# A change to a kernel

A Trainium2 kernel in raw Bass. Each change is traced through the code before it is run; then its result is given, and at the end why.

## The inputs

From the reference program:

~~~python
kernel_name = 'mk_seq_postln_d1_jaxref_r4_e1f632'
~~~

The reference program's inputs, by name, type and shape:

~~~text
L0_attn_X: float32 [8, 1024, 256]
L0_attn_W_Q: float32 [256, 256]
L0_attn_W_K: float32 [256, 256]
L0_attn_W_V: float32 [256, 256]
L0_ffn_w_gate: float32 [704, 256]
L0_ffn_w_up: float32 [704, 256]
L0_ffn_w_down: float32 [256, 704]
~~~

## The kernel

This version passes the check below. Parts that the changes do not touch are left out, as marked.

~~~python
from contextlib import ExitStack
import concourse.bass as bass
from concourse import mybir
F32 = mybir.dt.float32
F32R = mybir.dt.float32r
I32 = mybir.dt.int32
ALU = mybir.AluOpType
ACT = mybir.ActivationFunctionType
AX_X = mybir.AxisListType.X
NB = 8
L = 1024
D = 256
F = 704
P = 128
QB = 16
NT = L // P
TILES = NB * NT
DH = D // P
CW = 512
FC = 6
# ... lines 21 to 23 left out
GAMMA = 0.9
# ... lines 25 to 32 left out
X_STEP = {1: 0, 5: 1}
# ... lines 34 to 37 left out
class Batch:
    def __init__(self, b, reg=None):
        self.b, self.reg = b, reg
    def lin(self, k, c):
        return k * self.b + c if self.reg is None else self.reg * k + (k + c)
    def odd(self, plus=0):
        return (self.b + plus) % 2 if self.reg is None else (self.reg + (1 + plus)) % 2
    def has_next(self):
        return self.reg is not None or 0 <= self.b < NB - 1
class Tile:
    def __init__(self, batch, j, lag):
        self.batch, self.off, self.lag = batch, j - lag, lag
        self.slot = (j - lag) % NT
    def n(self, k=1, c=0):
        return self.batch.lin(NT * k, k * self.off + c)
    def ok(self):
        return self.batch.reg is not None or 0 <= NT * self.batch.b + self.off < TILES
# ... lines 55 to 62 stand in the diff
        def sb(name, shape, dt=F32):
            return ctx.enter_context(nc.sbuf_tensor(name, shape, dt))
        def ps(name, shape):
            return ctx.enter_context(nc.psum_tensor(name, shape, F32))
        def sem(name):
            return ctx.enter_context(nc.semaphore(name))
        wqkv_h = sb("wqkv_h", [P, DH, 3 * D], F32R)
        wqkv_l = sb("wqkv_l", [P, DH, 3 * D], F32R)
# ... lines 71 to 74 left out
        k_h = sb("k_h", [P, 2 * DH * L], F32R)
        k_l = sb("k_l", [P, 2 * DH * L], F32R)
        v_h = sb("v_h", [P, 2 * NT * D], F32R)
        v_l = sb("v_l", [P, 2 * NT * D], F32R)
        q_h = sb("q_h", [P, 2, DH, CW], F32R)
        q_l = sb("q_l", [P, 2, DH, CW], F32R)
        xt_h = sb("xt_h", [P, DH, CW], F32R)
        xt_l = sb("xt_l", [P, DH, CW], F32R)
        pt_h = sb("pt_h", [P, NT, P], F32R)
        pt_l = sb("pt_l", [P, NT, P], F32R)
        xqt_h = sb("xqt_h", [P, DH, P], F32R)
        xqt_l = sb("xqt_l", [P, DH, P], F32R)
        ht_h = sb("ht_h", [P, FC, P], F32R)
        ht_l = sb("ht_l", [P, FC, P], F32R)
# ... lines 89 to 95 stand in the diff
        rot_b = sb("rot_b", [P, 2, CW])
        r1 = sb("r1", [P, D])
        x1 = sb("x1", [P, 4, D])
# ... lines 99 to 120 left out
        ps_s = ps("ps_s", [P, 2, CW])
        ps_t = ps("ps_t", [P, 2, 4, P])
        ps_g = ps("ps_g", [P, 2, CW])
# ... lines 124 to 135 stand in the diff
        pt_done = sem("pt_done")
        o_done = sem("o_done")
        xqt_done = sem("xqt_done")
# ... lines 139 to 145 stand in the diff
        wt_done = sem("wt_done")
        exp_done = sem("exp_done")
        pth_done = sem("pth_done")
        xqth_done = sem("xqth_done")
        hth_done = sem("hth_done")
        xth_done = sem("xth_done")
        tanh_done = sem("tanh_done")
        kqh_done = sem("kqh_done")
# ... lines 154 to 156 left out
        wqkvh_done = sem("wqkvh_done")
# ... lines 158 to 160 left out
        ptl_done = sem("ptl_done")
# ... lines 162 to 193 left out
        xtl_done = sem("xtl_done")
        vl_done = sem("vl_done")
        rotmul_done = sem("rotmul_done")
        wqkvl_done = sem("wqkvl_done")
# ... lines 198 to 201 left out
        rot_done = sem("rot_done")
        kql_done = sem("kql_done")
# ... lines 204 to 230 left out
        def values_chunk(batch, j):
            return V_STEP.get(j) if batch.has_next() else None
        def projecting(batch, j):
            return rotation(batch, j) is not None or values_chunk(batch, j) is not None
        WR = FC + 2
        WG = FC + 3
        x1_flat = x1[:].rearrange("p a n -> p (a n)")
# ... lines 238 to 243 stand in the diff
        def w_rows(n):
            return LAST if n == FC - 1 else P
        def w_values(n):
            return w_buffers[n][0:w_rows(n), 0:2 * D if n < FC else F]
        def w_magnitude(n):
            return w_magnitudes[n % 2][0:w_rows(n), 0:2 * D if n < FC else F]
        def w_scale(n):
            return w_scales[n % 3][0:w_rows(n), :, 0:(2 * D if n < FC else F) // QB]
        def w_bank(g):
            return (ps_o if g < 5 and g % 2 == 0 else ps_y)[:].rearrange("p (a n) -> p a n", a=4)
        def w_bank_free(g):
# ... lines 255 to 266 stand in the diff
                return dram[bass.ds(tile.n(), 1)].rearrange("o p d -> (o p) d")
            def load_weights(n):
                if n in w_load_after:
                    sp.wait_ge(wt_done, w_load_after[n])
                if n < FC:
                    for g, w in enumerate((wg, wu)):
                        sp.dma_start(w_values(n)[:, g * D:(g + 1) * D], w[n * P:n * P + w_rows(n), :])\
                            .then_inc(w_arrived[n], 16)
                else:
# ... lines 276 to 293 stand in the diff
                t = Tile(batch, j, 0)
                if t.ok():
# ... lines 296 to 304 stand in the diff
                if j == 5 and batch.has_next():
                    wait(sp, rotmul_done, batch.lin(8, 8 + 4))
                    sp.dma_start(rope_t[:], rope[1]).then_inc(rope_in, 16)
                t = Tile(batch, j, LAG)
                if t.ok():
                    wait(sp, y2_done, t.n(1, 1))
                    sp.dma_start(tile_of(out_tiles, t), yout[:]).then_inc(out_stored, 16)
            def after_step(j):
                if j == 0:
                    for n in range(FC, WR):
                        load_weights(n)
            run_batches(sp, step, after_step)
# ... lines 317 to 328 stand in the diff
                for i, src in enumerate(sources):
# ... lines 330 to 338 stand in the diff
                    product(ps_g[:, m, :],
                            [(wqkv_h[:, a, cols], wqkv_l[:, a, cols], xt_h[:, a, :], xt_l[:, a, :])
                             for a in range(DH)], done if m == 1 else None)
            def values(bank):
                for n in range(4):
                    rows = slice(n * P, (n + 1) * P)
                    product(bank[:, n // 2, (n % 2) * D:(n % 2 + 1) * D],
                            [(xt_h[:, a, rows], xt_l[:, a, rows], wqkv_h[:, a, 2 * D:], wqkv_l[:, a, 2 * D:])
                             for a in range(DH)], v_done if n == 3 else None)
            def weight_transposes(g):
                if g < FC:
                    pe.wait_ge(wquant_done, g + 1)
                    sources = [w_values(g)[:, m * P:(m + 1) * P] for m in range(4)]
                else:
                    pe.wait_ge(wquant_done, WR)
                    sources = [h[:, a, c * P:(c + 1) * P] for c in (2 * (g - FC), 2 * (g - FC) + 1) for a in range(2)]
# ... lines 355 to 382 stand in the diff
                cols = slice((j % 4) * P, (j % 4 + 1) * P)
                product(ps_s[:, kc, :],
                        [(q_h[:, j // 4, a, cols], q_l[:, j // 4, a, cols], key(k_h, a, kc), key(k_l, a, kc))
                         for a in range(DH)], s_done if kc == 1 else None)
            def gate_up(r):
                for g in range(2):
                    cols = slice(r * FH, (r + 1) * FH)
                    product(ps_g[:, g, 0:FH],
                            [(xqt_h[:, a, :], xqt_l[:, a, :], wgu_h[:, a, g, cols], wgu_l[:, a, g, cols])
                             for a in range(DH)], gu_done if g == 1 else None)
            def step(batch, j):
# ... lines 394 to 401 stand in the diff
                rot, c_v = rotation(batch, j), values_chunk(batch, j)
                if now.ok():
                    wait(pe, kql_done, batch.lin(4, 3 + j // 4))
# ... lines 405 to 408 left out
                if rot is not None or c_v is not None:
                    wait(pe, h_done, dn.n(2, 2))
                    if not dn.ok():
                        pe.wait_ge(rotmul_done, 6)
                        pe.wait_ge(vl_done, 2)
# ... lines 414 to 431 stand in the diff
                    if isinstance(gu.n(), int) and gu.n() == 0:
                        pe.wait_ge(wtl_done, WG)
# ... lines 434 to 448 stand in the diff
                    if rot is not None:
                        wait(pe, rotmul_done, batch.lin(8, 8 * rot[2] + 2 * rot[3] + 2))
                    if c_v is not None:
                        wait(pe, vl_done, batch.lin(2, 2 + c_v + 1))
                    gate_up(0)
                if fin.ok():
# ... lines 455 to 458 left out
                    product(ps_y[:, 0:D], [(ht_h[:, n, :], ht_l[:, n, :], wd_h[:, n, :], wd_l[:, n, :])
                                           for n in range(FC)], y_done)
                if dn.ok():
# ... lines 462 to 469 stand in the diff
                    wait(pe, h_done, gu.n(2, 1))
                    gate_up(1)
            def after_step(j):
                for g in {0: (3, 4), 1: range(5, WG)}.get(j, ()):
                    weight_transposes(g)
# ... lines 475 to 493 stand in the diff
                if n >= 2:
                    act.wait_ge(wgrid_done, n - 1)
                nc.scalar.activation(w_magnitude(n), w_values(n), ACT.Abs, scale=MAGIC).then_inc(wabs_done, 1)
            def weight_high(g):
                act.wait_ge(wt_done, g + 1)
                if g < FC:
                    r = w_rows(g)
                    dst = wgu_h[:, :, :, g * P:g * P + r].rearrange("p a g n -> p g a n")
                    src = w_bank(g).rearrange("p (g a) n -> p g a n", g=2)[:, :, :, 0:r]
                else:
                    m = g - FC
# ... lines 505 to 524 stand in the diff
            act.wait_ge(v_done, 1)
# ... lines 526 to 543 stand in the diff
                def tanh(tile, r):
                    wait(act, gu_done, tile.n(2, r + 1))
# ... lines 546 to 548 left out
                    nc.scalar.activation(th[:, r, :], ps_g[:, 0, 0:FH], ACT.Tanh, scale=0.5).then_inc(tanh_done, 1)
                if dn.ok():
                    tanh(dn, 1)
                if prev.ok():
                    wait(act, o_done, prev.n())
                    for g in range(2):
                        wait(act, pt_done, prev.n(2, g + 1))
                        nc.scalar.copy(pt_h[:, 4 * g:4 * g + 4, :], ps_t[:, g]).then_inc(pth_done, 1)
# ... lines 557 to 561 left out
                def high_of_turned():
                    which, c, on, n = turned
                    wait(act, rot_done, batch.lin(8, 8 * on + 2 * n + 2))
                    wait(act, s_done, batch.lin(NT, 4 if which == 0 and on else 0))
# ... lines 566 to 576 left out
                if c is not None:
                    wait(act, v_done, batch.lin(2, 2 + c + 1))
                    wait(act, o_done, batch.lin(NT, 0))
                    v_high(batch.odd(1), c)
                def x1_high():
                    if gu.ok():
                        wait(act, xqt_done, gu.n(1, 1))
                        wait(act, gu_done, gu.n(2, 0))
                        nc.scalar.copy(xqt_h[:], ps_xqt).then_inc(xqth_done, 1)
# ... lines 586 to 590 left out
                def exponential():
                    if now.ok():
# ... lines 593 to 595 left out
                        if j == 0 and batch.b == 0 and batch.reg is None:
                            act.wait_ge(wqkvl_done, 2)
                        nc.scalar.activation(prob[:], ps_s[:].rearrange("p a n -> p (a n)"), ACT.Exp,
                                             bias=nmax[:, now.slot % 2:now.slot % 2 + 1], scale=1.0,
                                             accum_out=esum[:, now.slot % 2:now.slot % 2 + 1])\
                            .then_inc(exp_done, 1)
                if j in X_STEP and batch.has_next():
# ... lines 603 to 611 stand in the diff
                if gu.ok():
                    tanh(gu, 0)
# ... lines 614 to 620 left out
                if dn.ok():
                    wait(act, y_done, dn.n())
                    wait(act, ht_done, dn.n(2, 1))
                    nc.scalar.copy(ht_h[:, 0:4, :], ps_t[:, 0]).then_inc(hth_done, 1)
                    wait(act, ht_done, dn.n(2, 2))
                    nc.scalar.copy(ht_h[:, 4:FC, :], ps_t[:, 1, 0:2]).then_inc(hth_done, 1)
            def after_step(j):
                if j == 0:
                    weight_high(3)
                    weight_high(4)
                    for n in range(5, WR):
                        weight_magnitude(n)
                elif j == 1:
                    for g in range(5, WG):
                        weight_high(g)
            run_batches(act, step, after_step)
        @block.vector
        def _(dve):
            tt = nc.vector.tensor_tensor
# ... lines 640 to 657 stand in the diff
            def block_scales(sc, done, sign=1):
                nc.vector.tensor_scalar(sc[:, 1, :], sc[:, 2, :], TIES_DOWN / 6.0, MIN_SCALE, ALU.mult, ALU.max)
                nc.vector.tensor_scalar(sc[:, 0, :], sc[:, 2, :], sign / 6.0, sign * MIN_SCALE, ALU.mult,
# ... lines 661 to 664 left out
            def probs_low(tile, g):
                wait(dve, pth_done, tile.n(2, g + 1))
                tt(pt_l[:, 4 * g:4 * g + 4, :], ps_t[:, g], pt_h[:, 4 * g:4 * g + 4, :].bitcast(F32),
                   ALU.subtract).then_inc(ptl_done, 1)
            def h_low(tile, g):
                lo, n = ((0, 4), (4, 2))[g]
                wait(dve, hth_done, tile.n(2, g + 1))
                tt(ht_l[:, lo:lo + n, :], ps_t[:, g, 0:n], ht_h[:, lo:lo + n, :].bitcast(F32),
                   ALU.subtract).then_inc(htl_done, 1)
            def magic(e, done):
                nc.vector.tensor_scalar(e, e, SUBNORMAL, MAGIC, ALU.max, ALU.mult).then_inc(done, 1)
            def weight_units(rounds):
                for n in rounds:
                    dve.wait_ge(w_arrived[n], 32 if n < FC else 16)
# ... lines 679 to 687 left out
                for n in rounds:
                    v, sc = w_values(n), w_scale(n)
                    dve.wait_ge(hinv_done, n + 1)
                    tt(blocks(v), blocks(v), sc[:, 1, :].unsqueeze(2).to_broadcast([v.shape[0], sc.shape[2], QB]),
                       ALU.mult).then_inc(wn_done, 1)
            def weight_grid(rounds):
                for n in rounds:
                    dve.wait_ge(wabs_done, n + 1)
                    stt(out=w_values(n), in0=w_magnitude(n), scalar=FLOOR, in1=w_values(n), op0=ALU.max,
                        op1=ALU.add).then_inc(wshift_done, 1)
                for n in rounds:
                    dve.wait_ge(wshift_done, n + 1)
                    stt(out=w_values(n), in0=w_magnitude(n), scalar=FLOOR, in1=w_values(n), op0=ALU.max,
                        op1=ALU.subtract).then_inc(wgrid_done, 1)
            def weight_low(g):
                dve.wait_ge(wth_done, g + 1)
                if g < FC:
                    r = w_rows(g)
                    dst = wgu_l[:, :, :, g * P:g * P + r].rearrange("p a g n -> p g a n")
                    hi = wgu_h[:, :, :, g * P:g * P + r].rearrange("p a g n -> p g a n")
                    src = w_bank(g).rearrange("p (g a) n -> p g a n", g=2)[:, :, :, 0:r]
                else:
                    m = g - FC
                    dst = wd_l[:, 2 * m:2 * m + 2, :].rearrange("p c (a n) -> p c a n", a=2)
# ... lines 712 to 755 stand in the diff
                now, prev, gu, dn, fin, end = (Tile(batch, j, lag) for lag in range(6))
                rot, c_v = rotation(batch, j), values_chunk(batch, j)
                def silu(tile, r):
                    wait(dve, tanh_done, tile.n(2, r + 1))
                    stt(out=th[:, r, :], in0=th[:, r, :], scalar=1.0, in1=ps_g[:, 0, 0:FH],
                        op0=ALU.add, op1=ALU.mult).then_inc(silu_done, 1)
# ... lines 762 to 765 left out
                    stt(out=h[:, tile.slot % 2, r * FH:(r + 1) * FH], in0=th[:, r, :], scalar=0.5,
                        in1=ps_g[:, 1, 0:FH], op0=ALU.mult, op1=ALU.mult).then_inc(h_done, 1)
# ... lines 768 to 770 left out
                def h_max():
                    if dn.ok():
                        wait(dve, h_done, dn.n(2, 2))
                        wait(dve, hq_done, dn.n())
                        block_max(hv, hsc, hmax_done)
                def h_scales():
                    if dn.ok():
                        wait(dve, hmax_done, dn.n(1, WR + 1))
                        block_scales(hsc, hscale_done)
                def h_reciprocals():
                    if dn.ok():
                        wait(dve, hscale_done, dn.n(1, WR + 1))
                        reciprocals(hsc, hinv_done)
# ... lines 784 to 788 left out
                def x_grid():
                    if gu.ok():
                        wait(dve, xshift_done, gu.n(1, 1))
                        stt(out=xv[:], in0=xe[:], scalar=FLOOR, in1=xv[:], op0=ALU.max, op1=ALU.subtract)\
                            .then_inc(xgrid_done, 1)
                def xqt_low():
# ... lines 795 to 805 stand in the diff
                        nc.vector.reciprocal(rinv[:], esum[:, prev.slot % 2:prev.slot % 2 + 1])\
                            .then_inc(rinv_done, 1)
# ... lines 808 to 817 left out
                def h_shift():
                    if dn.ok():
                        wait(dve, hmagic_done, dn.n(1, 1))
                        tt(hv, hv, he[:], ALU.add).then_inc(hshift_done, 1)
                if projecting(batch, j):
# ... lines 823 to 831 left out
                    if rot is not None:
                        which, c, on, n = rot
                        wait(dve, rope_in, batch.lin(32, 32 * on + 16 * (c + 1)))
                        wait(dve, k_done if which else q_done, batch.lin(2, 2 * on + c + 1))
                        wait(dve, kql_done, batch.lin(4, 4 * on + n))
# ... lines 837 to 840 left out
                    else:
                        wait(dve, vh_done, batch.lin(2, 2 + c_v + 1))
                        v_low(batch.odd(1), c_v)
                        xqt_low()
                        h_magic()
                    h_shift()
# ... lines 847 to 869 stand in the diff
                    wait(dve, o_done, prev.n(1, 1))
                    stt(out=r1[:], in0=ps_o[:, 0:D], scalar=rinv[:, 0:1], in1=xres[:],
                        op0=ALU.mult, op1=ALU.add).then_inc(r1_done, 1)
# ... lines 873 to 879 left out
                if prev.ok():
# ... lines 881 to 883 left out
                    nc.vector.tensor_scalar(ve1[:], mv1[:, 1:2], EPS, None, ALU.add).then_inc(ve1_done, 1)
                if gu.ok():
                    silu(gu, 0)
                if prev.ok():
                    wait(dve, rs1_done, prev.n(1, 1))
                    nc.vector.tensor_scalar(x1[:, prev.slot % 4, :], r1[:], mv1[:, 0:1], rs1[:, 0:1],
                                            ALU.subtract, ALU.mult).then_inc(x1_done, 1)
                if fin.ok():
                    wait(dve, y_done, fin.n(1, 1))
                    wait(dve, y2_done, fin.n())
                    tt(r2[:], ps_y[:, 0:D], x1[:, fin.slot % 4, :], ALU.add).then_inc(r2_done, 1)
# ... lines 895 to 915 left out
                if fin.ok():
                    wait(dve, mv2_done, fin.n(1, 1))
                    wait(dve, rs2_done, fin.n())
                    nc.vector.tensor_scalar(ve2[:], mv2[:, 1:2], EPS, None, ALU.add).then_inc(ve2_done, 1)
            def after_step(j):
# ... lines 921 to 927 left out
                elif j == 1:
                    for g in range(5, WG):
                        weight_low(g)
            run_batches(dve, step, after_step)
        @block.gpsimd
        def _(pool):
# ... lines 934 to 951 stand in the diff
                n = src.shape[1] // QB
                return tt(blocks(dst), blocks(src), sc[:, which, :].unsqueeze(2).to_broadcast([P, n, QB]), ALU.mult)
            def weight_values(n):
                pool.wait_ge(wgrid_done, n + 1)
# ... lines 956 to 978 stand in the diff
                now, prev, gu, dn, fin = (Tile(batch, j, lag) for lag in range(5))
                rot = rotation(batch, j)
                turned = rotation(batch, j - 1)
                hv = h[:, dn.slot % 2, 0:F]
                def h_units():
                    if dn.ok():
                        wait(pool, hinv_done, dn.n(1, WR + 1))
                        times_scale(hv, hv, hsc, 1).then_inc(hn_done, 1)
# ... lines 987 to 990 left out
                def low_of_turned():
                    which, c, on, n = turned
                    wait(pool, kqh_done, batch.lin(4, 4 * on + n + 1))
                    rotated_low(which, batch.odd(on), c)
                if projecting(batch, j):
                    if turned is not None:
                        rotate_odd()
                    h_units()
                    x_quantised()
                    if turned is not None:
# ... lines 1001 to 1009 stand in the diff
                if dn.ok():
                    wait(pool, hgrid_done, dn.n(1, 1))
                    times_scale(hv, hv, hsc, 0).then_inc(hq_done, 1)
                if prev.ok():
                    wait(pool, ve1_done, prev.n(1, 1))
                    wait(pool, x1_done, prev.n())
                    tt(rs1[:], ve1[:], mhalf[:], ALU.pow).then_inc(rs1_done, 1)
                if now.ok():
                    wait(pool, exp_done, now.n(1, 1))
                    lo = L - P - P * j
                    tt(prob[:], prob[:], decay_t[:, lo:lo + L], ALU.mult).then_inc(decayed, 1)
# ... lines 1021 to 1024 left out
                if fin.ok():
                    wait(pool, ve2_done, fin.n(1, 1))
                    wait(pool, y2_done, fin.n())
                    tt(rs2[:], ve2[:], mhalf[:], ALU.pow).then_inc(rs2_done, 1)
# ... lines 1029 to 1037 left out
def tables():
# ... lines 1039 to 1042 left out
    decay = np.power(f(GAMMA), np.abs(p - c + (L - P)).astype(f)).astype(f)
# ... lines 1044 to 1051 left out
    rope = np.stack([cos * scale, sin * scale, cos * down, sin * down], 0).astype(f)
    rope = rope.reshape(4, 2, CW, half).transpose(1, 3, 0, 2)
    return decay, np.ascontiguousarray(rope), np.eye(P, dtype=f)
def kernel(L0_attn_X, L0_attn_W_Q, L0_attn_W_K, L0_attn_W_V, L0_ffn_w_gate, L0_ffn_w_up, L0_ffn_w_down):
    import numpy as np
    import concourse.bacc as bacc
    from concourse.bass_utils import run_bass_kernel_spmd
    def even_then_odd(w):
        w = np.asarray(w)
        return np.ascontiguousarray(np.concatenate([w[:, 0::2], w[:, 1::2]], axis=1))
# ... lines 1062 to 1067 stand in the diff
        "w_gate": np.ascontiguousarray(L0_ffn_w_gate),
        "w_up": np.ascontiguousarray(L0_ffn_w_up),
        "w_down": np.ascontiguousarray(L0_ffn_w_down),
        "decay": decay,
        "rope": rope,
# ... lines 1073 to 1081 left out
~~~

## The check

Each version is built for the chip and then run in the instruction-level simulator with its race detector on. The run must end, and the outputs must be finite and agree with the reference within bounds. A version can fail by a data race, a semaphore race, a deadlock, NaN or inf, wrong values, a read of memory that it has not written, or a refusal by the build. The simulator fills memory that was never written with NaN and refuses most reads of bytes that still belong to an earlier tile.

## Change 1, to the kernel above

~~~diff
--- before.py
+++ after.py
@@ -55,8 +55,8 @@
 def wait(eng, sem, value):
     if not isinstance(value, int) or value > 0:
         eng.wait_ge(sem, value)
-def build(nc, x, wq, wk, wv, wg, wu, wd, decay, rope, ident_in, out):
-    x_pairs = x.rearrange("b (n a p) d -> (b n) p a d", a=2, p=P)
+def build(nc, x, xt, wq, wk, wv, wg, wu, wd, decay, rope, ident_in, out):
+    x_chunks = xt.rearrange("q (a p) n -> q p a n", p=P)
     x_tiles = x.rearrange("b (n p) d -> (b n) p d", p=P)
     out_tiles = out.rearrange("b (n p) d -> (b n) p d", p=P)
     with ExitStack() as ctx:
@@ -89,7 +89,7 @@
         ident = sb("ident_sb", [P, P])
         decay_t = sb("decay_t", [P, DTW])
         rope_t = sb("rope_t", [P, 4, CW])
-        xin = sb("xin", [P, 2, 2, D])
+        xin = sb("xin", [P, DH, CW])
         xres = sb("xres", [P, D])
         prob = sb("prob", [P, L])
         rot_a = sb("rot_a", [P, 2, CW])
@@ -124,12 +124,12 @@
         ps_o = ps("ps_o", [P, CW])
         ps_y = ps("ps_y", [P, CW])
         ps_xqt = ps_y[:, D:2 * D].rearrange("p (h n) -> p h n", h=DH)
-        xin_in = [sem("xin_in0"), sem("xin_in1")]
+        xin_in = sem("xin_in")
         xres_in = sem("xres_in")
         rope_in = sem("rope_in")
         ident_arrived = sem("ident_arrived")
         decay_arrived = sem("decay_arrived")
-        wqkv_arrived = sem("wqkv_arrived")
+        wqkv_arrived = [sem("wk_arrived"), sem("wq_arrived"), sem("wv_arrived")]
         w_arrived = [sem("w_arrived%d" % n) for n in range(FC + 2)]
         out_stored = sem("out_stored")
         s_done = sem("s_done")
@@ -139,7 +139,6 @@
         gu_done = sem("gu_done")
         ht_done = sem("ht_done")
         y_done = sem("y_done")
-        xt_done = sem("xt_done")
         k_done = sem("k_done")
         q_done = sem("q_done")
         v_done = sem("v_done")
@@ -238,6 +237,8 @@
         th_flat = th[:].rearrange("p a n -> p (a n)")
         w_buffers = [decay_t[:, 0:2 * D], decay_t[:, 2 * D:4 * D], x1_flat[:, 0:2 * D], h[:, 0, 0:F], h[:, 1, 0:F],
                      x1_flat[:, 2 * D:4 * D], h[:, 0, 0:F], h[:, 1, 0:F]]
+        rot_buffers = (rot_a[:], rot_b[:])
+        rot_borrowed = (prob[:].rearrange("p (a n) -> p a n", a=2), h[:, :, 0:CW])
         w_load_after = {FC: 4, FC + 1: 5}
         w_magnitudes = [he[:], th_flat]
         w_scales = [hsc[:]] + [t[:, 0:3 * (F // QB)].rearrange("p (a n) -> p a n", a=3) for t in (r2, yout)]
@@ -255,12 +256,12 @@
             return g if g > 5 else g - 1
         @block.sync
         def _(sp):
-            def load_pair(pair_q, at, value_sem):
-                sp.dma_start(xin[:, pair_q % 2], at).then_inc(value_sem, 16)
-            def pair_src(batch, q):
+            def load_chunk(batch, q):
                 if batch.reg is None:
-                    return x_pairs[batch.lin(4, q)]
-                return x_pairs[bass.ds(batch.lin(4, q), 1)].rearrange("o p a d -> (o p) a d")
+                    src = x_chunks[batch.lin(2, q)]
+                else:
+                    src = x_chunks[bass.ds(batch.lin(2, q), 1)].rearrange("o p a n -> (o p) a n")
+                sp.dma_start(xin[:], src).then_inc(xin_in, 16)
             def tile_of(dram, tile):
                 if tile.batch.reg is None:
                     return dram[tile.n()]
@@ -276,18 +277,19 @@
                     a = n - FC
                     sp.dma_start(w_values(n), wd[a * P:(a + 1) * P, :]).then_inc(w_arrived[n], 16)
             sp.dma_start(ident[:], ident_in).then_inc(ident_arrived, 16)
-            load_pair(0, x_pairs[0], xin_in[0])
-            load_pair(1, x_pairs[1], xin_in[1])
+            load_chunk(Batch(0), 0)
             sp.dma_start(rope_t[:], rope[0]).then_inc(rope_in, 16)
             load_weights(0)
             load_weights(1)
-            for q in range(2, 4):
-                sp.wait_ge(xt_done, q - 1)
-                load_pair(q, x_pairs[q], xin_in[q % 2])
-            for n in range(2, FC):
-                load_weights(n)
+            sp.wait_ge(xtl_done, 1)
+            load_chunk(Batch(0), 1)
+            load_weights(2)
+            load_weights(5)
             sp.wait_ge(rotmul_done, 4)
             sp.dma_start(rope_t[:], rope[1]).then_inc(rope_in, 16)
+            sp.wait_ge(rot_done, 4)
+            load_weights(3)
+            load_weights(4)
             sp.wait_ge(wt_done, 2)
             sp.dma_start(decay_t[:], decay).then_inc(decay_arrived, 16)
             def step(batch, j):
@@ -296,9 +298,8 @@
                     wait(sp, r1_done, t.n())
                     sp.dma_start(xres[:], tile_of(x_tiles, t)).then_inc(xres_in, 16)
                 if j in (0, 2) and batch.has_next():
-                    for q in (j, j + 1):
-                        wait(sp, xt_done, batch.lin(4, 4 + q - 1))
-                        load_pair(q, pair_src(batch, 4 + q), xin_in[q % 2])
+                    wait(sp, xtl_done, batch.lin(2, 2 + j // 2))
+                    load_chunk(batch, 2 + j // 2)
                 if j == 1 and batch.has_next():
                     wait(sp, rotmul_done, batch.lin(8, 8))
                     sp.dma_start(rope_t[:], rope[0]).then_inc(rope_in, 16)
@@ -317,12 +318,12 @@
             sp.wait_ge(out_stored, 16 * TILES)
         @block.tensor
         def _(pe):
-            def product(dst, terms, last_inc):
+            def product(dst, terms, last_inc, start=True, stop=True):
                 n = len(terms)
                 for i, (a_h, a_l, b_h, b_l) in enumerate(terms):
-                    pe.matmul(dst, a_h, b_h, start=(i == 0), stop=False)
+                    pe.matmul(dst, a_h, b_h, start=(start and i == 0), stop=False)
                     pe.matmul(dst, a_h, b_l, start=False, stop=False)
-                    mm = pe.matmul(dst, a_l, b_h, start=False, stop=(i == n - 1))
+                    mm = pe.matmul(dst, a_l, b_h, start=False, stop=(stop and i == n - 1))
                 if last_inc is not None:
                     mm.then_inc(last_inc, 1)
             def transposes(dst, sources, done):
@@ -330,9 +331,6 @@
                     r = src.shape[0]
                     mm = pe.transpose(dst[:, i, 0:r], src, ident[0:r, 0:r])
                 mm.then_inc(done, 1)
-            def x_transposes(q):
-                transposes(ps_t[:, q % 2], [xin[:, q % 2, a, hh * P:(hh + 1) * P] for hh in range(DH) for a in range(2)],
-                           xt_done)
             def project(which, done):
                 for m in range(2):
                     cols = slice(which * D + m * P, which * D + (m + 1) * P)
@@ -355,28 +353,21 @@
                 if w_bank_free(g) > 0:
                     pe.wait_ge(wtl_done, w_bank_free(g))
                 transposes(w_bank(g), sources, wt_done)
-            pe.wait_ge(ident_arrived, 16)
-            for q in range(2):
-                pe.wait_ge(xin_in[q], 16)
-                x_transposes(q)
             pe.wait_ge(wqkvl_done, 1)
-            pe.wait_ge(xtl_done, 2)
+            pe.wait_ge(xtl_done, 1)
             project(1, k_done)
-            pe.wait_ge(wqkvl_done, 2)
+            pe.wait_ge(wqkvl_done, 3)
             values(ps_s)
             pe.wait_ge(rotmul_done, 2)
             project(0, q_done)
-            for q in range(2, 4):
-                pe.wait_ge(xin_in[q % 2], 32)
-                x_transposes(q)
-            pe.wait_ge(xtl_done, 4)
+            pe.wait_ge(xtl_done, 2)
             pe.wait_ge(vl_done, 1)
             values(ps_s)
-            weight_transposes(0)
-            weight_transposes(1)
             pe.wait_ge(rotmul_done, 4)
             project(1, k_done)
-            weight_transposes(2)
+            pe.wait_ge(ident_arrived, 16)
+            for g in range(3):
+                weight_transposes(g)
             def scores(batch, j, kc):
                 def key(t, a, kc):
                     return t[:, bass.ds(batch.odd() * (DH * L) + (a * L + kc * CW), CW)]
@@ -394,8 +385,6 @@
                 now, prev, gu, dn, fin = (Tile(batch, j, lag) for lag in range(5))
                 if prev.ok():
                     wait(pe, decayed, prev.n(1, 1))
-                    if j - 1 in X_STEP and batch.has_next():
-                        wait(pe, xtl_done, batch.lin(4, 4 + 2 * X_STEP[j - 1] + 2))
                     for g in range(2):
                         wait(pe, htl_done, fin.n(2, g + 1))
                         transposes(ps_t[:, g], [prob[:, n * P:(n + 1) * P] for n in range(4 * g, 4 * g + 4)], pt_done)
@@ -414,18 +403,13 @@
                         wait(pe, rotmul_done, 8 if j else 6)
                 if rot is not None:
                     which, c, on, _ = rot
-                    wait(pe, xtl_done, batch.lin(4, 4 * on + 2 * c + 2))
+                    wait(pe, xtl_done, batch.lin(2, 2 * on + c + 1))
                     project(which, k_done if which else q_done)
                 if c_v is not None:
-                    wait(pe, xtl_done, batch.lin(4, 4 + 2 * c_v + 2))
+                    wait(pe, xtl_done, batch.lin(2, 2 + c_v + 1))
                     values(ps_g)
                 if now.ok():
                     scores(batch, j, 1)
-                if j in X_STEP and batch.has_next():
-                    for q in (2 * X_STEP[j], 2 * X_STEP[j] + 1):
-                        wait(pe, ptl_done, prev.n(2, q % 2 + 1))
-                        wait(pe, xin_in[q % 2], batch.lin(32, 32 + 16 * (q // 2 + 1)))
-                        x_transposes(q)
                 if gu.ok():
                     wait(pe, xq_done, gu.n(1, 1))
                     wait(pe, r2_done, fin.n())
@@ -434,15 +418,18 @@
                     transposes(ps_xqt, [xv[:, a * P:(a + 1) * P] for a in range(DH)], xqt_done)
                 if prev.ok():
                     vb = -1 if j == 0 else 0
-                    wait(pe, ptl_done, prev.n(2, 2))
+                    wait(pe, ptl_done, prev.n(2, 1))
                     wait(pe, vl_done, batch.lin(2, 2 * vb + 2))
                     wait(pe, r1_done, prev.n())
                     if isinstance(prev.n(), int) and prev.n() == 0:
                         pe.wait_ge(wtl_done, 5)
                     def val(t, n):
                         return t[:, bass.ds(batch.odd(vb) * (NT * D) + n * D, D)]
-                    product(ps_o[:, 0:D], [(pt_h[:, n, :], pt_l[:, n, :], val(v_h, n), val(v_l, n))
-                                           for n in range(NT)], o_done)
+                    def over_keys(tiles):
+                        return [(pt_h[:, n, :], pt_l[:, n, :], val(v_h, n), val(v_l, n)) for n in tiles]
+                    product(ps_o[:, 0:D], over_keys(range(NT // 2)), None, stop=False)
+                    wait(pe, ptl_done, prev.n(2, 2))
+                    product(ps_o[:, 0:D], over_keys(range(NT // 2, NT)), o_done, start=False)
                 if gu.ok():
                     wait(pe, xqtl_done, gu.n(1, 1))
                     wait(pe, h_done, gu.n(2, 0))
@@ -462,8 +449,6 @@
                     wait(pe, hq_done, dn.n(1, 1))
                     if prev.ok():
                         wait(pe, ptl_done, prev.n(2, 2))
-                    if j in X_STEP and batch.has_next():
-                        wait(pe, xtl_done, batch.lin(4, 4 + 2 * X_STEP[j] + 2))
                     transposes(ps_t[:, 0], [h[:, dn.slot % 2, n * P:(n + 1) * P] for n in range(4)], ht_done)
                     transposes(ps_t[:, 1], [h[:, dn.slot % 2, n * P:(n + 1) * P] for n in range(4, FC)], ht_done)
                 if gu.ok():
@@ -475,19 +460,18 @@
             run_batches(pe, step, after_step)
         @block.scalar
         def _(act):
-            def xt_high(q):
-                dst = xt_h[:, :, (q % 2) * D:(q % 2 + 1) * D].rearrange("p h (a n) -> p h a n", a=2)
-                nc.scalar.copy(dst, ps_t[:, q % 2].rearrange("p (h a) n -> p h a n", h=DH)).then_inc(xth_done, 1)
+            def xt_high():
+                nc.scalar.copy(xt_h[:], xin[:]).then_inc(xth_done, 1)
             def v_high(odd, c):
                 nc.scalar.copy(v_h[:, bass.ds(odd * (NT * D) + c * 4 * D, 4 * D)],
                                ps_g[:].rearrange("p a n -> p (a n)")).then_inc(vh_done, 1)
-            def rotated_high(which, odd, c):
+            def rotated_high(which, odd, c, src=rot_buffers[0]):
                 if which:
                     for a in range(DH):
                         ins = nc.scalar.copy(k_h[:, bass.ds(odd * (DH * L) + (a * L + c * CW), CW)],
-                                             rot_a[:, a, :])
+                                             src[:, a, :])
                 else:
-                    ins = nc.scalar.copy(q_h[:, c], rot_a[:])
+                    ins = nc.scalar.copy(q_h[:, c], src)
                 ins.then_inc(kqh_done, 1)
             def weight_magnitude(n):
                 act.wait_ge(wn_done, n + 1)
@@ -505,20 +489,20 @@
                     dst = wd_h[:, 2 * m:2 * m + 2, :].rearrange("p c (a n) -> p c a n", a=2)
                     src = w_bank(g).rearrange("p (c a) n -> p c a n", c=2)
                 nc.scalar.copy(dst, src).then_inc(wth_done, 1)
-            def first_rotated(n, which, c):
+            def first_rotated(n, which, c, src=rot_buffers[0]):
                 act.wait_ge(rot_done, 2 * n)
-                rotated_high(which, 0, c)
+                rotated_high(which, 0, c, src)
             for n, (w, dst) in enumerate(((wk, prob[:, 0:2 * D]), (wq, prob[:, 2 * D:4 * D]),
                                           (wv, th_flat[:, 0:2 * D]))):
                 act.dma_start(dst.rearrange("p (a n) -> p a n", a=DH), w.rearrange("(a p) n -> p a n", p=P))\
-                    .then_inc(wqkv_arrived, 16)
-            act.wait_ge(wqkv_arrived, 48)
-            for dst, src in ((wqkv_h[:, :, D:2 * D], prob[:, 0:2 * D]), (wqkv_h[:, :, 0:D], prob[:, 2 * D:4 * D]),
-                             (wqkv_h[:, :, 2 * D:], th_flat[:, 0:2 * D])):
-                act.copy(dst, src.rearrange("p (a n) -> p a n", a=DH)).then_inc(wqkvh_done, 1)
-            for q in range(2):
-                act.wait_ge(xt_done, q + 1)
-                xt_high(q)
+                    .then_inc(wqkv_arrived[n], 16)
+            for n, (src, at) in enumerate(((prob[:, 0:2 * D], slice(D, 2 * D)), (prob[:, 2 * D:4 * D], slice(0, D)),
+                                           (th_flat[:, 0:2 * D], slice(2 * D, 3 * D)))):
+                act.wait_ge(wqkv_arrived[n], 16)
+                act.copy(wqkv_h[:, :, at], src.rearrange("p (a n) -> p a n", a=DH)).then_inc(wqkvh_done, 1)
+                if n == 0:
+                    act.wait_ge(xin_in, 16)
+                    xt_high()
             weight_magnitude(0)
             act.wait_ge(wqkvl_done, 3)
             weight_magnitude(1)
@@ -526,18 +510,17 @@
             nc.scalar.copy(v_h[:, 0:4 * D], ps_s[:].rearrange("p a n -> p (a n)")).then_inc(vh_done, 1)
             first_rotated(1, 1, 0)
             act.wait_ge(q_done, 1)
-            for q in range(2, 4):
-                act.wait_ge(xt_done, q + 1)
-                xt_high(q)
-            weight_magnitude(2)
+            act.wait_ge(xin_in, 32)
+            xt_high()
+            first_rotated(2, 0, 0, rot_borrowed[0])
             act.wait_ge(v_done, 2)
             nc.scalar.copy(v_h[:, 4 * D:8 * D], ps_s[:].rearrange("p a n -> p (a n)")).then_inc(vh_done, 1)
+            weight_magnitude(2)
             weight_high(0)
             weight_high(1)
-            first_rotated(2, 0, 0)
+            first_rotated(3, 1, 1)
+            weight_high(2)
             weight_magnitude(3)
-            weight_high(2)
-            first_rotated(3, 1, 1)
             weight_magnitude(4)
             def step(batch, j):
                 now, prev, gu, dn, _, end = (Tile(batch, j, lag) for lag in range(6))
@@ -603,9 +586,8 @@
                     c = X_STEP[j]
                     wait(act, q_done, batch.lin(2, 2 + c))
                     wait(act, v_done, batch.lin(2, 2 + c))
-                    for q in (2 * c, 2 * c + 1):
-                        wait(act, xt_done, batch.lin(4, 4 + q + 1))
-                        xt_high(q)
+                    wait(act, xin_in, batch.lin(32, 32 + 16 * (c + 1)))
+                    xt_high()
                 if not projecting(batch, j):
                     h_magnitude()
                 exponential()
@@ -640,18 +622,13 @@
             stt = nc.vector.scalar_tensor_tensor
             def blocks(t):
                 return t.rearrange("p (n k) -> p n k", k=QB)
-            def xt_low(q):
-                dst = xt_l[:, :, (q % 2) * D:(q % 2 + 1) * D].rearrange("p h (a n) -> p h a n", a=2)
-                hi = xt_h[:, :, (q % 2) * D:(q % 2 + 1) * D].rearrange("p h (a n) -> p h a n", a=2)
-                tt(dst, ps_t[:, q % 2].rearrange("p (h a) n -> p h a n", h=DH), hi.bitcast(F32), ALU.subtract)\
-                    .then_inc(xtl_done, 1)
             def v_low(odd, c):
                 at = bass.ds(odd * (NT * D) + c * 4 * D, 4 * D)
                 tt(v_l[:, at], ps_g[:].rearrange("p a n -> p (a n)"), v_h[:, at].bitcast(F32), ALU.subtract)\
                     .then_inc(vl_done, 1)
-            def rot_mul(w, i):
+            def rot_mul(w, i, dst=rot_buffers):
                 tab = rope_t[:, 2 * w + i, :].unsqueeze(1).to_broadcast([P, 2, CW])
-                tt((rot_a, rot_b)[i][:], ps_g[:], tab, ALU.mult).then_inc(rotmul_done, 1)
+                tt(dst[i], ps_g[:], tab, ALU.mult).then_inc(rotmul_done, 1)
             def block_max(src, sc, done):
                 nc.vector.tensor_reduce(sc[:, 2, :], blocks(src), AX_X, ALU.max,
                                         apply_absolute_value=True).then_inc(done, 1)
@@ -712,44 +689,51 @@
                     hi = wd_h[:, 2 * m:2 * m + 2, :].rearrange("p c (a n) -> p c a n", a=2)
                     src = w_bank(g).rearrange("p (c a) n -> p c a n", c=2)
                 tt(dst, src, hi.bitcast(F32), ALU.subtract).then_inc(wtl_done, 1)
-            def first_rotation(n, which):
+            def first_rotation(n, which, dst=rot_buffers):
                 dve.wait_ge(rope_in, 16 * (1 if n < 3 else 2))
                 dve.wait_ge(k_done if which else q_done, 2 if n == 3 else 1)
-                if n > 1:
-                    dve.wait_ge(kql_done, n - 1)
-                rot_mul(which, 0)
-                rot_mul(which, 1)
+                if n == 3:
+                    dve.wait_ge(kql_done, 1)
+                rot_mul(which, 0, dst)
+                rot_mul(which, 1, dst)
             def first_values_low(c):
                 dve.wait_ge(vh_done, c + 1)
                 at = slice(c * 4 * D, (c + 1) * 4 * D)
                 tt(v_l[:, at], ps_s[:].rearrange("p a n -> p (a n)"), v_h[:, at].bitcast(F32), ALU.subtract)\
                     .then_inc(vl_done, 1)
             nc.vector.memset(h[:, :, F:FP], 0.0).then_inc(pad_zero, 1)
-            for n, (at, src) in enumerate(((slice(D, 2 * D), prob[:, 0:2 * D]), (slice(0, D), prob[:, 2 * D:4 * D]),
-                                           (slice(2 * D, 3 * D), th_flat[:, 0:2 * D]))):
+            for n, (src, at) in enumerate(((prob[:, 0:2 * D], slice(D, 2 * D)), (prob[:, 2 * D:4 * D], slice(0, D)),
+                                           (th_flat[:, 0:2 * D], slice(2 * D, 3 * D)))):
                 dve.wait_ge(wqkvh_done, n + 1)
                 tt(wqkv_l[:, :, at], src.rearrange("p (a n) -> p a n", a=DH), wqkv_h[:, :, at].bitcast(F32),
                    ALU.subtract).then_inc(wqkvl_done, 1)
-            for q in range(2):
-                dve.wait_ge(xth_done, q + 1)
-                xt_low(q)
+                if n == 0:
+                    dve.wait_ge(xth_done, 1)
+                    tt(xt_l[:], xin[:], xt_h[:].bitcast(F32), ALU.subtract).then_inc(xtl_done, 1)
             weight_units((0, 1))
             first_rotation(1, 1)
             first_values_low(0)
+            first_rotation(2, 0, rot_borrowed)
+            dve.wait_ge(xth_done, 2)
+            tt(xt_l[:], xin[:], xt_h[:].bitcast(F32), ALU.subtract).then_inc(xtl_done, 1)
             weight_grid((0, 1))
-            for q in range(2, 4):
-                dve.wait_ge(xth_done, q + 1)
-                xt_low(q)
             weight_units((2,))
-            first_rotation(2, 0)
             first_values_low(1)
+            first_rotation(3, 1)
+            dve.wait_ge(rotmul_done, 6)
+            tt(rot_a[:, 0, :], rot_a[:, 0, :], rot_b[:, 1, :], ALU.subtract).then_inc(rot_done, 1)
+            tt(rot_a[:, 1, :], rot_a[:, 1, :], rot_b[:, 0, :], ALU.add).then_inc(rot_done, 1)
             weight_grid((2,))
+            dve.wait_ge(kqh_done, 3)
+            for a in range(DH):
+                at = slice(a * L + CW, a * L + 2 * CW)
+                ins = tt(k_l[:, at], rot_a[:, a, :], k_h[:, at].bitcast(F32), ALU.subtract)
+            ins.then_inc(kql_done, 1)
             weight_low(0)
             weight_low(1)
             weight_units((3,))
-            first_rotation(3, 1)
+            weight_low(2)
             weight_grid((3,))
-            weight_low(2)
             weight_units((4,))
             weight_grid((4,))
             def step(batch, j):
@@ -795,11 +779,6 @@
                     if gu.ok():
                         wait(dve, xqth_done, gu.n(1, 1))
                         tt(xqt_l[:], ps_xqt, xqt_h[:].bitcast(F32), ALU.subtract).then_inc(xqtl_done, 1)
-                def next_x_low(i):
-                    if j in X_STEP and batch.has_next():
-                        q = 2 * X_STEP[j] + i
-                        wait(dve, xth_done, batch.lin(4, 4 + q + 1))
-                        xt_low(q)
                 def row_max():
                     if prev.ok():
                         wait(dve, exp_done, prev.n(1, 1))
@@ -847,23 +826,21 @@
                     row_max()
                 else:
                     x_shift()
+                    h_max()
+                    x_grid()
+                    h_scales()
                     if prev.ok():
                         probs_low(prev, 0)
-                    x_grid()
+                    h_reciprocals()
                     if prev.ok():
                         probs_low(prev, 1)
-                    h_max()
-                    h_scales()
-                    h_reciprocals()
                     xqt_low()
                     row_max()
-                    next_x_low(0)
                     h_magic()
                     h_shift()
                     if dn.ok():
                         wait(dve, hshift_done, dn.n(1, 1))
                         tt(hv, hv, he[:], ALU.subtract).then_inc(hgrid_done, 1)
-                    next_x_low(1)
                 if prev.ok():
                     wait(dve, rinv_done, prev.n(1, 1))
                     wait(dve, xres_in, prev.n(16, 16))
@@ -934,18 +911,18 @@
             tt = nc.gpsimd.tensor_tensor
             def blocks(t):
                 return t.rearrange("p (n k) -> p n k", k=QB)
-            def rotate_even(n):
+            def rotate_even(n, bufs=rot_buffers):
                 wait(pool, rotmul_done, n)
-                tt(rot_a[:, 0, :], rot_a[:, 0, :], rot_b[:, 1, :], ALU.subtract).then_inc(rot_done, 1)
-            def rotate_odd():
-                tt(rot_a[:, 1, :], rot_a[:, 1, :], rot_b[:, 0, :], ALU.add).then_inc(rot_done, 1)
-            def rotated_low(which, odd, c):
+                tt(bufs[0][:, 0, :], bufs[0][:, 0, :], bufs[1][:, 1, :], ALU.subtract).then_inc(rot_done, 1)
+            def rotate_odd(bufs=rot_buffers):
+                tt(bufs[0][:, 1, :], bufs[0][:, 1, :], bufs[1][:, 0, :], ALU.add).then_inc(rot_done, 1)
+            def rotated_low(which, odd, c, src=rot_buffers[0]):
                 if which:
                     for a in range(DH):
                         at = bass.ds(odd * (DH * L) + (a * L + c * CW), CW)
-                        ins = tt(k_l[:, at], rot_a[:, a, :], k_h[:, at].bitcast(F32), ALU.subtract)
+                        ins = tt(k_l[:, at], src[:, a, :], k_h[:, at].bitcast(F32), ALU.subtract)
                 else:
-                    ins = tt(q_l[:, c], rot_a[:], q_h[:, c].bitcast(F32), ALU.subtract)
+                    ins = tt(q_l[:, c], src, q_h[:, c].bitcast(F32), ALU.subtract)
                 ins.then_inc(kql_done, 1)
             nc.gpsimd.memset(mhalf[:], -0.5).then_inc(mhalf_set, 1)
             def times_scale(dst, src, sc, which):
@@ -956,23 +933,17 @@
                 v, sc = w_values(n), w_scale(n)
                 tt(blocks(v), blocks(v), sc[:, 0, :].unsqueeze(2).to_broadcast([v.shape[0], sc.shape[2], QB]),
                    ALU.mult).then_inc(wquant_done, 1)
-            def first_low(n, which, c):
-                pool.wait_ge(kqh_done, n)
-                rotated_low(which, 0, c)
             rotate_even(2)
             rotate_odd()
-            first_low(1, 1, 0)
+            pool.wait_ge(kqh_done, 1)
+            rotated_low(1, 0, 0)
+            rotate_even(4, rot_borrowed)
+            rotate_odd(rot_borrowed)
             weight_values(0)
-            weight_values(1)
-            rotate_even(4)
-            rotate_odd()
-            first_low(2, 0, 0)
-            weight_values(2)
-            rotate_even(6)
-            rotate_odd()
-            first_low(3, 1, 1)
-            weight_values(3)
-            weight_values(4)
+            pool.wait_ge(kqh_done, 2)
+            rotated_low(0, 0, 0, rot_borrowed[0])
+            for n in range(1, 5):
+                weight_values(n)
             pool.wait_ge(mhalf_set, 1)
             pool.wait_ge(decay_arrived, 16)
             def step(batch, j):
@@ -1001,9 +972,12 @@
                         low_of_turned()
                 else:
                     x_quantised()
+                    h_units()
                     if turned is not None:
                         rotate_odd()
-                    h_units()
+                if j in X_STEP and batch.has_next():
+                    wait(pool, xth_done, batch.lin(2, 2 + X_STEP[j] + 1))
+                    tt(xt_l[:], xin[:], xt_h[:].bitcast(F32), ALU.subtract).then_inc(xtl_done, 1)
                 if dn.ok() and projecting(batch, j):
                     wait(pool, hshift_done, dn.n(1, 1))
                     tt(hv, hv, he[:], ALU.subtract).then_inc(hgrid_done, 1)
@@ -1062,6 +1036,7 @@
     decay, rope, ident = tables()
     arrays = {
         "x": np.ascontiguousarray(L0_attn_X),
+        "x_t": np.ascontiguousarray(np.asarray(L0_attn_X).reshape(NB * L // CW, CW, D).transpose(0, 2, 1)),
         "w_q": even_then_odd(L0_attn_W_Q),
         "w_k": even_then_odd(L0_attn_W_K),
         "w_v": np.ascontiguousarray(L0_attn_W_V),
~~~

### Trace

1. Hunks in order.
   - `build` gains `xt`; `x_chunks` replaces `x_pairs`.
   - `xin` becomes `[P, DH, CW]` (1024 elements per partition, as before).
   - `xin_in` becomes one semaphore, `wqkv_arrived` three; `xt_done` goes.
   - `rot_buffers` and `rot_borrowed` (views of `prob` and `h`) appear.
   - SP: chunk loads gated on `xtl_done`; weights 2 and 5 load earlier, 3 and 4 after `rot_done` 4.
   - PE: `product` gains `start`/`stop`; x transposes go; prologue reordered; `xtl_done` values halved; `ps_o` product split.
   - ACT: `xt_high` copies from `xin`; prologue reordered.
   - DVE: `xt_low` goes; third rotation and its K low are done here; prologue and quantisation order altered.
   - Pool: second rotation in borrowed buffers; steady `xt_l`; `rotate_odd` after `h_units`.
   - Host: `"x_t"` array `[16, 256, 512]`, placed second.

2. Does the layout agree? Element `x_t[q, d, n]` is token `512q+n`, feature `d`. `"q (a p) n -> q p a n"` gives partition p, half a, token n, which is `xt_h[p, a, n]`. The old path put feature `hh*P+p` in half hh and tokens in order. Same contents. The call that binds the arrays to `build` is left out; the dictionary order matches the new signature.

3. First `xin` chunk. SP loads chunk 0 (`xin_in` 16). ACT waits 16, runs `xt_high` (`xth_done` 1). DVE waits `xth_done` 1, writes `xt_l` (`xtl_done` 1). SP waits 1, then overwrites `xin`. Both readers have finished, because DVE's increment follows ACT's.

4. Second chunk. ACT waits `q_done` 1 and `xin_in` 32 before overwriting `xt_h`. PE has by then run K, `values` and Q from chunk 0; the TensorE page of the Trainium skill states that matmuls complete in program order, so all reads are over. DVE's second `xt_l` follows `first_rotation(2, 0, ...)`, which waits `q_done` 1. Closed.

5. Is the borrowed `prob` still in use? It staged `wk` and `wq`. ACT's copies out end at `wqkvh_done` 2, which DVE waited for, and DVE's own reads are covered by its wait for `q_done` 1, since PE's Q0 comes after its `wqkvl_done` wait. `rot_mul` covers all `[P, 2, 512]`. The next writer after the borrowed rotation is the first Exp, after scores; PE waits `kql_done` 3 for those, which includes Pool's low from `prob`. Closed.

6. Borrowed `h[:, :, 0:CW]`. The earlier memset covers only `F:FP`. Weights 3 and 4 overwrite the region, but SP waits `rot_done` 4. Could DVE's own two `rot_done` increments reach 4 before Pool's second pair? DVE first passes `first_values_low(1)`, which waits `vh_done` 2; ACT makes that copy after `first_rotated(2, 0, 0, rot_borrowed[0])`, which waits `rot_done` 4. Only Pool can have supplied those four. No mixing.

7. Does the same question bite on `kql_done`? Pool makes increments 1 and 2; DVE makes the third after `kqh_done` 3. ACT gives `kqh_done` 3 after `weight_high(1)`, needing `wt_done` 2, needing `wquant_done` 2, and Pool runs `weight_values(1)` after `rotated_low(0, 0, 0, rot_borrowed[0])`. So Pool's second comes before DVE's. PE's wait for 3 needs all three in any order, and DVE's earlier wait for 1 can be met only by Pool. Closed.

8. DVE's third rotation overwrites `rot_a` and `rot_b`. It waits `kql_done` 1; Pool's low 1 waited `kqh_done` 1, and ACT's copy waited `rot_done` 2. All readers are done. The VectorE page warns that same-engine read-after-write needs a semaphore: `dve.wait_ge(rotmul_done, 6)` stands there, with 2+2+2 increments. Before `k_l`, `kqh_done` 3 implies `rot_done` 6. The slices `a*L+512..a*L+1024` are chunk 1, parity 0, what `rotated_low(1, 0, 1)` wrote.

9. Prologue deadlock walk.
   - PE: K0 needs `wqkvl_done` 1, `xtl_done` 1; values needs 3; Q0 needs `rotmul_done` 2; second values needs `xtl_done` 2, `vl_done` 1; K1 needs `rotmul_done` 4. DVE supplies each before waiting on a later PE result.
   - DVE at `first_values_low(1)` needs ACT's V copy, hence `rot_done` 4 (Pool, from `rotmul_done` 4) and `v_done` 2. Met.
   - `weight_grid((2,))` needs `wabs_done` 3; ACT runs `weight_magnitude(2)` before `weight_high(0)`, needing `wn_done` 3 from DVE's earlier `weight_units((2,))`.
   - DVE at `kqh_done` 3 needs ACT past `weight_high(1)`: `wt_done` 2, `wquant_done` 2, `wgrid_done` 2, already done.
   - PE's transpose 2 needs the first bank freed (`wtl_done` 1): DVE's `weight_low(0)` follows without needing transpose 2.
   - `weight_units((3,))`, `weight_low(2)`, `weight_grid((3,))` match ACT's high 2, magnitude 3. `weight_units` interiors are partly left out; scale slot 0 is reused at n = 3 after `weight_low(0)`, thus after Pool's read.
   No cycle.

10. PSUM in the prologue. Second `values(ps_s)` waits `vl_done` 1, DVE's last read; Q0 and K1 into `ps_g` wait `rotmul_done` 2 and 4. Step 0 scores wait `kql_done` 3, after DVE's second V low; its first project waits `rotmul_done` 6 and `vl_done` 2. No bank is shared at once.

11. Steady chunks. Batch b: SP at j = 0 waits `xtl_done` 2b+2 and loads chunk 2b+2; at j = 2 waits 2b+3 and loads 2b+3. ACT at j = 1 waits `xin_in` 32b+48, at j = 5 32b+64. For b = 0: 48 and 64, the third and fourth loads. For b = 6 the last chunk is 15, in bounds. b = 7 loads none. Register form adds k, so reg is b-1; consistent.

12. The PE transposes had placed `xt_high` behind all projections. Do `q_done` and `v_done` alone cover K? The prologue's order is K0, Q0, K1, with `n` = 3 left for batch 0's Q1; step waits `kql_done` 4*on+n keep this order. The step table is left out, but with that order K of a chunk precedes its Q on PE. At j = 1, `q_done` 2b+2 covers K1 and Q1; `v_done` 2b+2 covers V1. Pool's `xt_l` write follows `xth_done`, hence the same waits.

13. Pool's new block is SBUF to SBUF, F32R out like `q_l`, with no PSUM operand. It could stall Pool at j = 1 or 5 on ACT. Before its X block ACT needs `pt_done` (Pool's earlier step) and `x_quantised`, both earlier on Pool. `rotate_odd` now follows `h_units`, which needs `hinv_done`, hence DVE `probs_low(prev, 0)`, hence `pth_done`; ACT makes both pt copies before turning to rotations. No cycle in the printed lines.

14. DVE's reorder keeps `hmax_done` to `hscale_done` to `hinv_done` waits, and `h_max` still waits `hq_done` before replacing `hsc`. PE's `xqt` needs `x_grid`, which does not wait on `probs_low`.

15. Split `ps_o`: the first half starts the group with n = 0..3 and no stop; the second has `start=False`, stopping at its last. For matmuls the PSUM page clears bits only for `first_mm`, and nothing intervenes in `ps_o`. First-half operands are ready at `ptl_done` 2n+1, the second at 2n+2. `ps_t` still waits `ptl_done` 2 before h transposes.

16. No fault follows from the printed lines. The riskiest new access is the DMA of weights 3 and 4 over borrowed `h`, closed by `sp.wait_ge(rot_done, 4)` with ACT's `rot_done` 4 wait ahead of `vh_done` 2. The shared `kql_done` comes next, closed by Pool's program order before `weight_values(1)`. What remains uncertain is the left-out rotation table. Forecast: it passes.

Verdict before the run: it passes the check (chance of passing: 85 in 100).

### Result

The version passed the check.

## Why change 1 passed

A near version failed with a data race:

~~~text
RaceCondition: Single-core race (core 0)
WRITE(wqkv_h) without proper synchronization with prior op READ(wqkv_h) which is PE instruction #21, but this WRITE is only synchronized with PE instructions through #0.
Prior Instruction I-320 :  PE Matmult out=[dt.float32@ps_s_set+256:[[1024, 128], [1, 256]]] in=[dt.float32r@wqkv_h_set+512:[[1536, 128], [1, 256]], dt.float32r@xt_l_set+128:[[1024, 128], [1, 128]]] start_tensor_calc=False stop_tensor_calc=False tile_size=(128, 128) tile_position=(0, 0) 
[cut]
~~~

From that version to this one:

~~~diff
--- before.py
+++ after.py
@@ -357,5 +357,5 @@
             pe.wait_ge(xtl_done, 1)
             project(1, k_done)
-            pe.wait_ge(wqkvl_done, 2)
+            pe.wait_ge(wqkvl_done, 3)
             values(ps_s)
             pe.wait_ge(rotmul_done, 2)
~~~

The place where the near version breaks is the first `values(ps_s)`. It reads `wqkv_h[:, a, 2 * D:]` and its `wqkv_l` counterpart, the V third, which the ACT and DVE loops produce last (n = 2).

Before the change PE waited only `wqkvl_done` 2 there. The V third was protected indirectly: DVE ran all three `wqkv_l` subtractions before `xt_low`, so PE's earlier `xtl_done` 2 already implied `wqkvl_done` 3. The change moves the `xt_l` subtraction under `if n == 0:`. PE's `xtl_done` 1 now implies only `wqkvl_done` 1, so `pe.wait_ge(wqkvl_done, 3)` must carry the order. DVE's third increment also follows ACT's third copy through `dve.wait_ge(wqkvh_done, n + 1)`.

The near version keeps 2. Its message reports a WRITE of `wqkv_h` unordered with a PE READ at `wqkv_h_set+512`, paired with `xt_l_set+128` and output `ps_s_set+256`. Offset 512 is `2 * D`, and the operands fit the third matmul of `values` at n = 1. The cut message does not print the write; it is likely ACT's V copy. The wait of 3 also covers Q, which the loops produce second (n = 1), for `project(0, q_done)`.

The rule, from the code and message: an engine's waits must together, directly or by what they imply, cover every producer on another engine of what they guard. On-chip behaviour was not run.

The trace in hindsight. No single step decided the case. Step 9 came nearest with "values needs 3", but used the value only to exclude a cycle. It did not ask whether 2 would suffice, nor see that moving the `xt_l` subtraction removed the implied wait. Step 16 ranked borrowed `h` and shared `kql_done` as riskiest; their closings agree with the printed code, but the near version broke elsewhere.

Steps 2, 9, 12 and 13 rested partly on left-out lines: the binding call, the insides of `weight_units`, the rotation table and parts of the step bodies. The pass settles in the simulator the doubt about the rotation table left open in step 16, and shows no deadlock in that run.

To carry over. When a producer moves earlier in an engine's order, list what each wait on its semaphore formerly implied about other producers. Raise the consumers' direct waits to cover what is lost, as `wqkvl_done` 3 does for V here.
